# A change to a kernel

A Trainium2 kernel in raw Bass. Each change is traced through the code before it is run; then its result is given, and at the end why.

## The inputs

From the reference program:

~~~python
kernel_name = 'mk_flamingo_gated_d1_seqx_r4_3ae2ac'
~~~

The reference program's inputs, by name, type and shape:

~~~text
x: float32 [8, 512, 256]
ctx_1024: float32 [8, 512, 256]
g_xattn: float32 [1]
g_ffn: float32 [1]
L0_xattn_Wq: float32 [256, 256]
L0_xattn_bq: float32 [256]
L0_xattn_Wk: float32 [256, 256]
L0_xattn_bk: float32 [256]
L0_xattn_Wv: float32 [256, 256]
L0_xattn_bv: float32 [256]
L0_xattn_Wo: float32 [256, 256]
L0_xattn_bo: float32 [256]
L0_ffn_clip_x: float32 [1]
L0_ffn_clip_down: float32 [1]
L0_ffn_w_gate: float32 [704, 256]
L0_ffn_w_up: float32 [704, 256]
L0_ffn_w_down: float32 [256, 704]
~~~

## The kernel

This version passes the check below. Parts that the changes do not touch are left out, as marked.

~~~python
from contextlib import ExitStack
import concourse.bass as bass
from concourse import mybir
F32 = mybir.dt.float32
BF16 = mybir.dt.bfloat16
I16 = mybir.dt.int16
ALU = mybir.AluOpType
ACT = mybir.ActivationFunctionType
AX = mybir.AxisListType
RMAX = bass.bass_isa.ReduceOp.max
P = 128
B, S, D, H = 8, 512, 256, 16
DK = D // H
NC = S // P
DC = D // P
CT = B * P
BANK = 512
# ... lines 18 to 41 left out
def bcast_rows(vec, n):
    return vec.rearrange("(a n) -> a n", a=1).to_broadcast([P, n])
# ... lines 44 to 51 left out
class Chain:
    def __init__(self, eng, sem):
        self.eng, self.sem, self.n = eng, sem, 0
    def __call__(self, ins):
        self.n += 1
        ins.then_inc(self.sem, 1)
        self.eng.wait_ge(self.sem, self.n)
KRING = 4
PARTS = 3
NT = NC * B
# ... lines 62 to 67 stand in the diff
    if even is not None:
        sp.dma_start(even[0:HALF], rows(k_stack, 2 * p)).then_inc(loaded, 16)
    if both is not None:
        for j in range(2):
            sp.dma_start(both[j * HALF:(j + 1) * HALF], rows(q_stack, 2 * p + j)).then_inc(loaded, 16)
    if odd is not None:
        sp.dma_start(odd[HALF:P], rows(k_stack, 2 * p + 1)).then_inc(loaded, 16)
def prepare(nc, sem, x, ctx_in, wq, bq, wk, bk, wv, bv, wg, wu, wd, k_stack, q_stack, keep):
    wT, wd_T, w_scale, wd_row = keep["wT"], keep["wd_T"], keep["w_scale"], keep["wd_row"]
    stacked, vpad, xb, cb, drow, drq = (keep[n] for n in ("stacked", "vpad", "xb", "cb", "drow", "drq"))
# ... lines 78 to 80 left out
    with ExitStack() as es:
        def sb(name, shape, dt=F32):
            return es.enter_context(nc.sbuf_tensor(name, shape, dt))
# ... lines 84 to 89 left out
        wq_s = sb("wq_s", [P, DC, D])
        wk_s = sb("wk_s", [P, DC, D])
        wv_s = sb("wv_s", [P, DC, D])
        bv_s = sb("bv_s", [P, D])
        rest = sb("rest", [P, UB, BANK])
        parts = sb("parts", [P, GB, 3, CT], BF16)
        wrow = sb("wrow", [P, 2 * IC, D])
        wrq = sb("wrq", [P, 2 * IC, D], BF16)
        wq_p = sb("wq_p", [P, DC, D])
        wk_p = sb("wk_p", [P, DC, D])
# ... lines 100 to 110 left out
        psT = es.enter_context(nc.psum_tensor("psT", [P, 2, BANK], F32))
        psP = es.enter_context(nc.psum_tensor("psP", [P, PSLOTS, BANK], F32))
        psV = es.enter_context(nc.psum_tensor("psV", [P, 2, BANK], F32))
        s = {n: sem(n) for n in (
            "wk_loaded", "wq_loaded", "b_loaded", "v_w_loaded", "ffn_w_loaded", "v_projected", "v_stored", "id_f", "id_b", "ones_set", "var_ready", "root_ready",
# ... lines 116 to 118 left out
        x_loaded = [sem(f"x_loaded{i}") for i in range(2)]
        c_loaded = [sem(f"c_loaded{i}") for i in range(2)]
# ... lines 121 to 153 left out
        with nc.Block() as block:
            @block.sync
            def _(sp):
                def load_ctx(c):
                    sp.dma_start(cb[:, c % 2], c_v[c]).then_inc(c_loaded[c % 2], 16)
                def load_x(c):
                    sp.dma_start(xb[:, c % 2], x_v[c]).then_inc(x_loaded[c % 2], 16)
# ... lines 161 to 169 left out
                sp.dma_start(bv_s[:], bcast_rows(bv, D)).then_inc(s["v_w_loaded"], 16)
                load_ctx(1)
                load_x(1)
                for i, w in enumerate((wg, wu)):
# ... lines 174 to 179 left out
                for c in range(NC):
# ... lines 181 to 184 left out
                    for g in range(GROUPS):
# ... lines 186 to 196 left out
                        h0 = dc * (H // DC)
                        for r in written:
                            sp.dma_start(stack[c, h0:h0 + H // DC, r * DK:(r + 1) * DK, :].rearrange("h d x -> d h x"),
# ... lines 200 to 203 left out
            def _(pool):
                pool.memset(ones[:], 1.0).then_inc(s["ones_set"], 1)
# ... lines 206 to 208 left out
                pool.memset(keep["zero_w"][:], 0.0).then_inc(s["zeros_set"], 1)
                for u in range(NC * UN):
                    g, n = u // 2, u % 2
                    col = slice(n * BANK, (n + 1) * BANK)
                    pool.wait_ge(s["part2_ready"], u + 1)
                    nc.gpsimd.tensor_tensor(parts[:, g % GB, 2, col], rest[:, u % UB, :], parts[:, g % GB, 1, col],
# ... lines 215 to 219 left out
                pool.memset(vpad.rearrange("p c b (r e d) -> p (c b r) e d", e=3, d=DK)[:, :, 1, :], 0.0
                            ).then_inc(s["v_zeroed"], 1)
            @block.tensor
            def _(pe):
# ... lines 224 to 244 left out
                def project(c, i):
# ... lines 246 to 255 left out
                    for kc in range(DC):
                        last = nc.tensor.matmul(psP[:, u % PSLOTS, :], w_p[:, kc, dc * P:(dc + 1) * P],
                                                aT[:, kc, n * BANK:(n + 1) * BANK],
                                                start=kc == 0, stop=kc == DC - 1)
                    last.then_inc(s["projected"], 1)
                def project_v(v):
                    c, b2 = v // (B // 2), v % (B // 2)
# ... lines 263 to 266 left out
                    for j in range(2):
                        b = 2 * b2 + j
                        for kc in range(DC):
                            last = nc.tensor.matmul(psV[:, v % 2, j * D:(j + 1) * D],
                                                    cT[:, c % 2, kc, b * P:(b + 1) * P], wv_s[:, kc, :],
                                                    start=kc == 0, stop=kc == DC - 1)
# ... lines 273 to 293 left out
                pe.wait_ge(s["ones_set"], 1)
# ... lines 295 to 312 left out
                pe.wait_ge(s["ones_set"], 1)
# ... lines 314 to 318 left out
            def _(act):
# ... lines 320 to 322 left out
                def copy_ctx(k):
# ... lines 324 to 328 left out
                    nc.scalar.activation(cT[:, c % 2, w // 2, (w % 2) * BANK:(w % 2 + 1) * BANK],
                                         psT[:, k % 2, :], ACT.Copy).then_inc(s["c_copied"], 1)
                def store_weights(t):
                    act.wait_ge(s["w_turned"], t + 1)
                    if t < 2 * IC:
                        nc.scalar.activation(
                            wT[:, t // IC, :, (t % IC) * P:(t % IC + 1) * P],
                            psT[:, t % 2, :].bitcast(BF16)[:, 0:2 * P].rearrange("p (c n) -> p c n", n=P),
                            ACT.Copy).then_inc(s["w_stored"], 1)
                    else:
                        nc.scalar.activation(wd_T[:, t - 2 * IC, :], psT[:, t % 2, :].bitcast(BF16)[:, 0:D],
                                             ACT.Copy).then_inc(s["w_stored"], 1)
                def second_part(u):
                    g, n = u // 2, u % 2
                    act.wait_ge(s["rest_ready"], u + 1)
                    nc.scalar.activation(parts[:, g % GB, 1, n * BANK:(n + 1) * BANK], rest[:, u % UB, :],
                                         ACT.Copy).then_inc(s["part2_ready"], 1)
                act.wait_ge(s["ones_set"], 1)
                nc.scalar.activation(warm[:], ones[:, 0:B], ACT.Sqrt).then_inc(s["warmed"], 1)
                def permute(w_p, w_s, loaded):
                    act.wait_ge(s[loaded], 16)
                    nc.scalar.activation(w_p[:].rearrange("p c (e d h) -> p (c e) d h", e=DC, d=DK),
                                         w_s[:].rearrange("p c (e h d) -> p (c e) d h", e=DC, d=DK),
                                         ACT.Copy).then_inc(s["w_permuted"], 1)
# ... lines 353 to 357 left out
                for c in range(NC):
                    for i in range(UN):
# ... lines 360 to 366 left out
                        nc.scalar.activation(parts[:, g % GB, 0, n * BANK:(n + 1) * BANK], psP[:, u % PSLOTS, :],
# ... lines 368 to 384 left out
                nc.scalar.activation(wd_row[:], psT[:, 0, 0:D], ACT.Copy).then_inc(s["w_stored"], 1)
            @block.vector
            def _(dve):
                step = Chain(dve, s["chain"])
                def variance(c):
                    xc = xb[:, c % 2]
                    dve.wait_ge(x_loaded[c % 2], 16 * (c // 2 + 1))
# ... lines 392 to 410 left out
                def copy_x(k):
# ... lines 412 to 415 left out
                    nc.vector.tensor_copy(xT[:, c % 2, w // 2, (w % 2) * BANK:(w % 2 + 1) * BANK],
                                          psT[:, k % 2, :]).then_inc(s["x_copied"], 1)
                def store_v(v):
                    c, b2 = v // (B // 2), v % (B // 2)
# ... lines 420 to 422 left out
                    for j in range(2):
                        last = nc.vector.tensor_tensor(
                            vpad[:, c, 2 * b2 + j, :].rearrange("p (r e d) -> p r e d", e=3, d=DK)[:, :, 0:3:2, :],
                            psV[:, v % 2, j * D:(j + 1) * D].rearrange("p (r e d) -> p r e d", e=2, d=DK),
# ... lines 427 to 465 left out
                for c in range(NC):
                    for i in range(UN):
# ... lines 468 to 473 left out
                        nc.vector.scalar_tensor_tensor(
                            out=rest[:, u % UB, :], in0=psP[:, u % PSLOTS, :], scalar=(bk_s, bq_s)[m][:, dc:dc + 1],
                            in1=parts[:, g % GB, 0, n * BANK:(n + 1) * BANK], op0=ALU.add, op1=ALU.subtract
# ... lines 477 to 492 left out
def maxima(nc, sem, k_stack, q_stack, keep):
    shift, stacked = keep["shift"], keep["stacked"]
    LANES = 2
# ... lines 496 to 499 left out
    COUPLES = H // 2
    with ExitStack() as es:
        def head_tile(name):
            return es.enter_context(nc.sbuf_tensor(name, [P, NC, CT], BF16))
# ... lines 504 to 506 left out
        copies = es.enter_context(nc.sbuf_tensor("copies", [P, RING, COPIED, LANES * S], BF16))
        spare = es.enter_context(nc.sbuf_tensor("spare_exp", [P, 1], F32))
        high = es.enter_context(nc.sbuf_tensor("high", [P, NC, LANES * S], BF16))
        ps = es.enter_context(nc.psum_tensor("ps_max", [P, NC, LANES * S], F32))
        even_loaded, odd_loaded = ([sem(f"{n}{i}") for i in range(2)] for n in ("even_loaded", "odd_loaded"))
        scored, copied, direct, updated, tiles_zeroed, folded = (
            sem(n) for n in ("max_scored", "max_copied", "max_direct", "max_updated", "tiles_zeroed", "max_folded"))
        with nc.Block() as block:
            @block.sync
            def _(sp):
                for p in range(COUPLES):
                    if p >= 2:
                        sp.wait_ge(scored, 2 * (p - 1) * UNITS)
# ... lines 520 to 528 left out
                sp.wait_ge(scored, (H - 2) * UNITS)
                for h in range(H):
# ... lines 531 to 534 left out
            def _(pe):
                for g in range(H * GROUPS):
# ... lines 537 to 547 left out
                    for kc in range(NC):
                        if g and kc == COPIED:
                            pe.wait_ge(direct, g)
                        elif g:
                            pe.wait_ge(copied, g * COPIED + (kc + 1 - COPIED))
                        for j in range(LANES):
                            b = bp * LANES + j
                            last = nc.tensor.matmul(
                                ps[:, kc, j * S:(j + 1) * S], k_head[:, kc, b * P:(b + 1) * P],
                                q_both[p % 2].rearrange("p c (b q) -> p c b q", q=P)[:, :, b, :], start=True, stop=True)
                        last.then_inc(scored, 1)
            @block.gpsimd
            def _(pool):
                zeros = (k_odd[0], slice(0, HALF)), (k_even[1], slice(HALF, P)), (k_odd[1], slice(0, HALF))
                for n, (tile, rows) in enumerate(zeros):
# ... lines 563 to 566 left out
            def _(act):
                for g in range(H * GROUPS):
                    if g > RING:
                        act.wait_ge(updated, g - RING)
                    for kc in range(COPIED):
                        act.wait_ge(scored, g * NC + (kc + 1))
                        dst = copies[:, g % RING, kc, :] if g else high[:, kc, :]
                        nc.scalar.activation(dst, ps[:, kc, :], ACT.Copy).then_inc(copied, 1)
                nc.scalar.activation(spare[:], keep["zero_w"][:, 0:1], ACT.Exp)
            @block.vector
            def _(dve):
                for g in range(H * GROUPS):
                    dve.wait_ge(scored, g * NC + NC)
                    if g == 0:
                        nc.vector.tensor_copy(high[:, COPIED, :], ps[:, COPIED, :]).then_inc(direct, 1)
                        continue
                    dve.wait_ge(direct, g)
                    nc.vector.tensor_tensor(high[:, COPIED, :], ps[:, COPIED, :], high[:, COPIED, :], ALU.max
# ... lines 585 to 590 left out
                dve.wait_ge(updated, GROUPS * H - 1)
                dve.wait_ge(direct, GROUPS * H)
                nc.vector.tensor_tensor(shift[:], high[:, :, 0:S], high[:, :, S:2 * S], ALU.max).then_inc(folded, 1)
def store_sums(sp, rows_out, out_s, stored, some=range(B)):
    for b in some:
        rows = slice(32 * (b % (B // 2)), 32 * (b % (B // 2) + 1))
        sp.dma_start(rows_out[:, :, b, :].rearrange("a (r p) q -> p (a r) q", p=32),
                     out_s[rows, :].rearrange("p (r b q) -> p r b q", b=2, q=P)[:, :, b // (B // 2), :]).then_inc(stored, 16)
def attend(nc, sem, k_stack, q_stack, out_parts, ffn_small, x_first, keep):
    vpad, shift, ks, qs, out_s = keep["vpad"], keep["shift"], keep["ks"], keep["qs"], keep["out_s"]
    k_loaded, q_loaded, stored = keep["k_loaded"], keep["q_loaded"], keep["stored"]
    HB = B // 2
    STEPS = NC * H
    ALL = NC * STEPS
    PAIRS = H // 2
    CHUNK = NC * PAIRS
    ALL_PAIRS = NC * CHUNK
    LAG = 10
    RING = 11
    BLOCKS = 2 * B
    QP = P // 2
    SCORES = 3
    BO_STEPS = 5
    BANKS = 4
    BANK_HEADS = H // BANKS
    STORE_AT = 26
    BANK_PAIRS = BANK_HEADS // 2
    GATHER_AT = [LAG - PAIRS + BANK_PAIRS * (j + 1) for j in range(BANKS)]
    Q_STEPS = {STEPS - H + h + 2 * h // 3: h for h in range(H)}
    POOL_BLOCKS = (8, 14, 14, 13, 14, 13, 13, 13)
    END_BLOCKS = 6
    FIRST_GROUPS = ((0,), (1, 2), (3, 4), (5, 6), (7,))
    GROUPS = ((0, 1), (2, 3), (4, 5), (6,), (7,))
    def pool_share(p):
        return END_BLOCKS if p >= ALL_PAIRS - PAIRS else POOL_BLOCKS[p % PAIRS]
    def groups(r):
        for group in GROUPS if r else FIRST_GROUPS:
            p = r * PAIRS + group[0]
# ... lines 629 to 635 left out
    FIRST_PRESET = 4 * LAG + 4
    def preset(n):
        return n % 4 == 0 and FIRST_PRESET <= n < 4 * ALL_PAIRS
    def shift_at(qc, kc):
        return keep["shift"][:, kc, bass.ds(qc * P, P)].rearrange("p (a q) -> p a q", a=1)
    with ExitStack() as es:
        def sb(name, shape, dt=F32):
            return es.enter_context(nc.sbuf_tensor(name, shape, dt))
        e = sb("e", [P, RING, QP, BLOCKS, 2])
        partial = sb("partial", [P, QP, len(GROUPS) + 1, 2])
# ... lines 646 to 654 stand in the diff
                                       "bo_split"))
        def e_at(p, z0, z1):
            return e[:, p % RING, :, z0:z1, :]
        def by_pairs(vec, n):
            return vec.rearrange("p (q a i) -> p q a i", a=1, i=2).to_broadcast([P, QP, n, 2])
        with nc.Block() as block:
            @block.sync
            def _(sp):
                def chunk(qc, first, last):
                    for i in range(STEPS):
# ... lines 665 to 668 left out
                        sp.wait_ge(scored, qc * (2 * STEPS) + (2 * i + 2))
                        nxt = (i + KRING) % STEPS
                        sp.dma_start(ks[:, nxt % KRING, :], k_stack[nxt // H, nxt % H]
# ... lines 672 to 679 left out
                def store(qc, b):
                    if b == 0:
                        sp.wait_ge(gathered, BANKS * (qc + 1))
                    store_sums(sp, out_parts[bass.ds(qc, 1)], out_s, stored, (b,))
                wo, bo, *scalars = ffn_small
                sp.dma_start(out_s[:, 0:D], bcast_rows(bo, D)).then_inc(bo_loaded, 16)
                chunk(0, True, False)
                for qc in range(1, NC - 1):
                    chunk(qc, False, False)
                chunk(NC - 1, False, True)
# ... lines 690 to 701 stand in the diff
                    kc, h = i // H, i % H
                    n = qc * (2 * STEPS) + 2 * i + half
                    bank = ps[n % SCORES]
                    if half == 0:
                        pe.wait_ge(k_loaded[i % KRING], (qc * (STEPS // KRING) + (i // KRING + 1)) * 16)
                        if kc == 0:
                            pe.wait_ge(q_loaded[h], (qc + 1) * 16)
                    if n >= SCORES:
                        pe.wait_ge(exped, n - SCORES + 1)
                    if preset(n):
                        pe.wait_ge(shift_set, (n - FIRST_PRESET) // 4 + 1)
                    else:
                        nc.tensor.matmul(bank[:], minus[:], shift_at(qc, kc).to_broadcast([P, HB, P]),
                                         start=True, stop=False, skip_group_check=True)
                    for j in range(HB):
                        b = half * HB + j
                        last = nc.tensor.matmul(bank[:, j * P:(j + 1) * P], ks[:, i % KRING, b * P:(b + 1) * P],
                                                qs[:, h, b * P:(b + 1) * P], start=False, stop=j == HB - 1,
                                                skip_group_check=True)
                    last.then_inc(scored, 1)
                def times_v(p):
                    pe.wait_ge(pool_scaled, p + 1)
                    pe.wait_ge(dve_scaled, p + 1)
# ... lines 725 to 740 stand in the diff
                    for j in range(CHUNK):
                        for half in range(4):
                            scores(qc, 2 * j + half // 2, half % 2)
                        if LAG <= j < LAG + PAIRS and (j - LAG) % BANK_PAIRS == 0:
                            bank = (j - LAG) // BANK_PAIRS
                            if not first:
                                pe.wait_ge(gathered, BANKS * (qc - 1) + bank + 1)
                            clear(bank)
                        if j >= LAG or not first:
                            times_v(qc * CHUNK + j - LAG)
# ... lines 751 to 764 stand in the diff
                        if p >= RING:
                            act.wait_ge(multiplied, p - RING + 1)
                        for half in range(4):
                            n = 4 * p + half
                            act.wait_ge(scored, n + 1)
                            nc.scalar.activation(
                                e_at(p, half * HB, (half + 1) * HB).rearrange("p q z i -> p z q i"),
                                ps[n % SCORES][:].rearrange("p (z q i) -> p z q i", z=HB, i=2),
                                ACT.Exp, scale=DK ** -0.5).then_inc(exped, 1)
                            if preset(n + SCORES - 1):
                                act.wait_ge(exped, n)
                                nc.scalar.activation(ps[(n - 1) % SCORES][:].rearrange("p (b q) -> p b q", q=P),
                                                     shift_at((p + 1) // CHUNK, (p + 1) % CHUNK // PAIRS).to_broadcast([P, HB, P]),
                                                     ACT.Copy, scale=-1.0).then_inc(shift_set, 1)
                        if j in GATHER_AT and not first:
                            if j == GATHER_AT[0]:
                                if qc >= 2:
                                    act.wait_ge(stored, 16 * B * (qc - 1))
                                else:
                                    act.wait_ge(bo_split, BO_STEPS)
# ... lines 785 to 792 left out
            def _(pool):
                def split_bias():
                    step = Chain(pool, bo_split)
                    left, parts = out_s[:, 0:D], keep["bo_parts"]
                    mid, low = slice(32, 64), slice(64, 96)
                    pool.wait_ge(bo_loaded, 16)
                    step(nc.gpsimd.tensor_copy(parts[:], left[0:96]))
                    nc.gpsimd.tensor_tensor(left[mid], left[mid], parts[mid], ALU.subtract)
                    step(nc.gpsimd.tensor_tensor(left[low], left[low], parts[low], ALU.subtract))
                    nc.gpsimd.tensor_copy(parts[mid], left[mid])
# ... lines 803 to 808 stand in the diff
                    if p % PAIRS == 0:
                        pool.wait_ge(recip_ready, r + 1)
                    share = pool_share(p)
                    part = e_at(p, 0, share)
                    nc.gpsimd.tensor_tensor(part, part, by_pairs(recip[:, r % 2, :], share), ALU.mult
                                            ).then_inc(pool_scaled, 1)
            @block.vector
            def _(dve):
                def scale(p):
                    r = p // PAIRS
                    if p % PAIRS == 0:
                        dve.wait_ge(recip_copied, r + 1)
                    share = pool_share(p)
                    part = e_at(p, share, BLOCKS)
                    nc.vector.tensor_tensor(part, part, by_pairs(recip_v[:, (r % 2) * P:(r % 2 + 1) * P], BLOCKS - share),
                                            ALU.mult).then_inc(dve_scaled, 1)
                def add_up(p, n, k):
                    dve.wait_ge(exped, 4 * (p + n))
# ... lines 827 to 829 left out
                def invert(r, n):
# ... lines 831 to 836 left out
                    if r >= 2:
                        dve.wait_ge(pool_scaled, (r - 1) * PAIRS)
                    nc.vector.reciprocal(recip[:, r % 2, :], summed[:]).then_inc(recip_ready, 1)
                    dve.wait_ge(recip_ready, r + 1)
                    nc.vector.tensor_copy(recip_v[:, (r % 2) * P:(r % 2 + 1) * P], recip[:, r % 2, :]
                                          ).then_inc(recip_copied, 1)
                for r in range(NC * NC):
                    for k, (p, n) in enumerate(groups(r)):
                        if r:
                            if k == 0:
                                dve.wait_ge(sum_done, groups_before(r) + r)
                            if p % PAIRS < PAIRS - 1:
                                for i in range(n):
                                    scale(p + i - PAIRS)
                                if p % PAIRS + n == PAIRS - 1:
                                    scale(p + n - PAIRS)
                        add_up(p, n, k)
# ... lines 854 to 862 stand in the diff
    PAIRS = B // 2
    PAIR_ITEMS = 2 * IC - 1
    ITEMS = NB // 2 * PAIR_ITEMS
    def first_item(n):
        return n // 2 * PAIR_ITEMS + (n % 2) * (IC - 1)
    def items_of(n):
# ... lines 869 to 874 left out
    with ExitStack() as es:
        def sb(name, shape, dt=F32):
            return es.enter_context(nc.sbuf_tensor(name, shape, dt))
# ... lines 878 to 881 left out
        x2 = sb("x2", [P, NT, D])
        xn = sb("xn", [P, NT, D])
        xmax = sb("xmax", [P, NB])
        amax = sb("amax", [P, 4])
        x_scale = sb("x_scale", [P, 3])
        h_scale = sb("h_scale", [P, 3])
        hmax = sb("hmax", [P, NB // 2 * PAIR_ITEMS // 2])
# ... lines 889 to 895 stand in the diff
        x_loaded = keep["x_loaded"]
        written = sem("f_written")
        turning = ExitStack()
        psX = turning.enter_context(nc.psum_tensor("psX", [P, DC, BANK], F32))
        def turn(pe, n, m):
            if n >= NB:
                return
            if n:
                pe.wait_ge(s["rounded"], DC * (n - 1) + m + 1)
            for k in range(TB):
                last = nc.tensor.transpose(psX[:, m, k * P:(k + 1) * P], xn[:, n * TB + k, m * P:(m + 1) * P], ident_f[:])
            last.then_inc(s["xn_turned"], 1)
# ... lines 908 to 914 stand in the diff
            rstd = sb1("rstd4", [P, NT])
            nbias = sb1("nbias", [P, NT])
            spare = sb1("spare", [P, 1])
            SLOTS = 5
            psY = e1.enter_context(nc.psum_tensor("psY", [P, SLOTS, BANK], F32))
            psS = e1.enter_context(nc.psum_tensor("psS", [P, 4, BANK // 4], F32))
            ve, tmp, newton = psS[:, 0, 0:NT], psS[:, 1, 0:NT], psS[:, 2, 0:NT]
            with nc.Block() as block:
                @block.sync
                def _(sp):
                    for c in range(NC):
                        if c:
                            sp.dma_start(x2[:, c * B:(c + 1) * B, :], x_v[c]).then_inc(x_loaded[c], 16)
                        else:
                            store_sums(sp, out_parts[NC - 1:NC], keep["out_s"], keep["stored"])
                        if c == 1:
                            sp.wait_ge(keep["stored"], 16 * B * NC)
                            sp.dma_start(oT[:, NC - 1], out_parts[NC - 1].rearrange("(m p) b q -> p m (b q)", p=P)
# ... lines 933 to 939 stand in the diff
                        t = slice(2 * n, 2 * n + 2)
                        if n % PAIRS == 0:
                            pool.wait_ge(x_loaded[c], 16)
                        pool.wait_ge(s["y_scaled"], n + 1)
                        nc.gpsimd.tensor_tensor(x2[:, t, :], xn[:, t, :], x2[:, t, :] if c else keep["x_first"][:, t, :],
                                                ALU.add).then_inc(s["x2_ready"], 1)
                    pool.wait_ge(s["xmax_ready"], 1)
# ... lines 947 to 969 stand in the diff
                        turn(pe, 0, m)
                    pe.wait_ge(s["y_scaled"], NT // 2)
                    pe.wait_ge(s["xmax_ready"], 1)
                    spin(nc, 3, psY[:, 0, :], wT[:, 0, 0, 0:P], wT[:, 0, 0, 0:BANK])
                @block.scalar
                def _(act):
                    act.wait_ge(keep["small_loaded"], 16 * 5)
                    nc.scalar.activation(tanh_g[:], gates[:, 0:2], ACT.Tanh).then_inc(s["tanh_ready"], 1)
# ... lines 978 to 984 stand in the diff
                    def root_of(c):
                        act.wait_ge(s["var_ready"], c + 1)
                        t = slice(c * B, (c + 1) * B)
                        nc.scalar.activation(root[:, t], ve[:, t], ACT.Sqrt).then_inc(s["root_ready"], 1)
                    def normal(n):
                        act.wait_ge(s["shift_ready"], n // 2 + 1)
# ... lines 991 to 994 left out
                    for c in range(NC):
                        for b2 in range(PAIRS):
                            scaled(c * PAIRS + b2)
                            if c and b2 == 1:
# ... lines 999 to 1007 left out
                def _(dve):
                    step = Chain(dve, s["chain1"])
                    def statistics(n):
                        dve.wait_ge(s["x2_ready"], n + 1)
# ... lines 1012 to 1020 left out
                    def scale_and_shift(c):
# ... lines 1022 to 1030 left out
                        nc.vector.scalar_tensor_tensor(out=nbias[:, t], in0=mv[:, t, 0], scalar=-1.0, in1=newton[:, t],
                                                       op0=ALU.mult, op1=ALU.mult).then_inc(s["shift_ready"], 1)
# ... lines 1033 to 1037 left out
                    for c in range(NC):
                        for b2 in range(PAIRS):
                            statistics(c * PAIRS + b2)
                            if b2 == 1 and c:
                                scale_and_shift(c - 1)
                        variance(c)
                        if c == NC - 1:
                            dve.wait_ge(s["exp_ready"], 1)
# ... lines 1046 to 1051 left out
                    for k in range((NB - 1) * TB, NT):
# ... lines 1053 to 1065 left out
        with ExitStack() as e2:
            xi = e2.enter_context(nc.sbuf_tensor("xi", [P, 2, DC, BANK], I16))
            xqT = e2.enter_context(nc.sbuf_tensor("xqT", [P, 2, DC, BANK], BF16))
            sil = e2.enter_context(nc.sbuf_tensor("sil", [P, SB, BANK], F32))
            up = e2.enter_context(nc.sbuf_tensor("up", [P, 2, BANK], F32))
            ones_row = e2.enter_context(nc.sbuf_tensor("ones_row", [1, P], F32))
            top = e2.enter_context(nc.sbuf_tensor("top", [1, 1], F32))
            psG = e2.enter_context(nc.psum_tensor("psG", [P, GB, BANK], F32))
            psU = e2.enter_context(nc.psum_tensor("psU", [P, UB, BANK], F32))
            turned_max, spread_max = (psX[:, i, :] for i in range(2))
# ... lines 1076 to 1090 left out
            with nc.Block() as block:
                @block.scalar
                def _(act):
                    def rounds(n, m):
# ... lines 1095 to 1099 left out
                        nc.scalar.activation(xi[:, n % 2, m], psX[:, m], ACT.Copy, scale=x_scale[:, 2:3]
# ... lines 1101 to 1103 left out
                    for n in range(NB):
                        for i, k in enumerate(items_of(n)):
# ... lines 1106 to 1111 left out
                            if by_pool(k):
# ... lines 1113 to 1115 left out
                                nc.scalar.activation(up[:, m % 2, :], psU[:, k % UB, :], ACT.Copy,
# ... lines 1117 to 1132 left out
                def _(dve):
# ... lines 1134 to 1139 left out
                    def part_max(part):
                        wait_product(dve, 2 * part + 1)
                        return nc.vector.tensor_reduce(hmax[:, part:part + 1], hs[:, 2 * part:2 * part + 2], AX.XY, ALU.max,
# ... lines 1143 to 1145 left out
                    for n in range(NB):
                        for i, k in enumerate(items_of(n)):
                            j = tile_of(k)
                            if not by_pool(k):
                                dve.wait_ge(s["sil_ready"], k + 1)
                                nc.vector.scalar_tensor_tensor(
                                    out=hs[:, k, :], in0=psU[:, k % UB, :],
# ... lines 1153 to 1168 left out
                def _(pool):
                    pool.memset(ones_row[:], 1.0).then_inc(s["ones_row_set"], 1)
                    for k in range(ITEMS):
                        if by_pool(k):
                            m = counts(k)[1]
                            pool.wait_ge(s["u_ready"], m + 1)
                            nc.gpsimd.tensor_tensor(hs[:, k, :], up[:, m % 2, :], sil[:, k % SB, :],
                                                    ALU.mult).then_inc(s["h_pool"], 1)
                @block.tensor
                def _(pe):
                    spin(nc, 4, psG[:, 1, :], wT[:, 0, 0, 0:P], wT[:, 0, 0, 0:BANK])
                    for n in range(NB):
                        pe.wait_ge(s["xqT_ready"], n + 1)
                        for i, k in enumerate(items_of(n)):
# ... lines 1183 to 1206 left out
                    spin(nc, 12, psX[:, 1, :], wT[:, 0, 0, 0:P], wT[:, 0, 0, 0:BANK])
# ... lines 1208 to 1214 left out
        turning.close()
        with ExitStack() as e3:
            RING = 2 * PAIR_ITEMS
            hq = e3.enter_context(nc.sbuf_tensor("hq", [P, RING, BANK], BF16))
            hi = e3.enter_context(nc.sbuf_tensor("hi", [P, PAIR_ITEMS, BANK], I16))
# ... lines 1220 to 1224 left out
            psD = e3.enter_context(nc.psum_tensor("psD", [P, 4, 2 * BANK], F32))
            with nc.Block() as block:
                @block.scalar
                def _(act):
                    for n in range(NB):
                        if n >= 2:
                            act.wait_ge(s["hq_ready"], n - 1)
                        for a, z in halves(n):
                            nc.scalar.activation(hi[:, in_ring(a, z, PAIR_ITEMS)], hs[:, a:z], ACT.Copy,
                                                 scale=h_scale[:, 2:3]).then_inc(s["h_rounded"], 1)
                @block.vector
                def _(dve):
# ... lines 1237 to 1241 left out
                    def scaled(n, half):
# ... lines 1243 to 1245 left out
                        nc.vector.tensor_tensor(
                            xn[:, t, :], psD[:, n % 4, half * BANK:(half + 1) * BANK].rearrange("p (t d) -> p t d", d=D),
                            row[:].rearrange("p (a d) -> p a d", a=1).to_broadcast([P, HALF, D]), ALU.mult
# ... lines 1249 to 1271 left out
                def _(pe):
                    spin(nc, 6, psD[:, 3, 0:BANK], wd_T[:, 0, 0:P], wd_T[:, 0:2, :])
                    for n in range(NB):
# ... lines 1275 to 1277 left out
                        for t in range(TB):
                            for j in range(IC - 1):
                                k = (halves(n)[0][0] + j) % RING
                                nc.tensor.matmul(psD[:, n % 4, t * D:(t + 1) * D], hq[:, k, t * P:(t + 1) * P],
# ... lines 1282 to 1284 left out
                            last = nc.tensor.matmul(psD[:, n % 4, t * D:(t + 1) * D], hq[rows, k, t * P:(t + 1) * P],
# ... lines 1286 to 1296 left out
def flamingo_block(nc, x, ctx_in, g_x, g_f, wq, bq, wk, bk, wv, bv, wo, bo, clip_x, clip_d, wg, wu, wd, out):
    k_stack = nc.dram_tensor("k_stack", [NC, H, P, CT], BF16, kind="Internal").ap()
    q_stack = nc.dram_tensor("q_stack", [NC, H, P, CT], BF16, kind="Internal").ap()
    out_parts = nc.dram_tensor("out_parts", [NC, D, B, P], F32, kind="Internal").ap()
    with ExitStack() as ctx:
        def sem(name):
            return ctx.enter_context(nc.semaphore(name))
        def sb(name, shape, dt):
            return ctx.enter_context(nc.sbuf_tensor(name, shape, dt))
        V_LEN = (H // 2) * 3 * DK
        sizes = (("qs", H * CT // 2), ("vpad", NC * B * V_LEN), ("ks", KRING * CT // 2), ("out_s", 4 * BANK))
        arena = sb("arena", [P, NT // TB * IC * BANK], F32)
# ... lines 1309 to 1312 left out
        assert at <= NT // TB * IC * BANK
        tokens = piece["qs"].rearrange("p (m i b d) -> p m i b d", m=2, i=2, d=D)
        keep = {
            "wT": sb("wT", [P, 2, DC, IC * P], BF16),
            "wd_T": sb("wd_T", [P, IC, D], BF16),
            "w_scale": sb("w_scale", [P, 2 * IC + DC], F32),
            "wd_row": sb("wd_row", [P, D], F32),
# ... lines 1320 to 1325 stand in the diff
            "out_s": piece["out_s"],
            "xb": tokens[:, 0], "cb": tokens[:, 1],
            "drow": piece["out_s"][:, 0:DC * I].rearrange("p (c n) -> p c n", n=I),
            "drq": piece["ks"].bitcast(BF16)[:, 0:DC * I].rearrange("p (c n) -> p c n", n=I),
            "oT": piece["qs"].rearrange("p (c m x) -> p c m x", c=NC, m=DC),
            "k_first": piece["qs"][:, 0:B * D].bitcast(BF16).rearrange("p (c x) -> p c x", c=NC),
            "q_first": piece["qs"][:, 2 * B * D:3 * B * D].bitcast(BF16).rearrange("p (c x) -> p c x", c=NC),
            "hs": arena[:].rearrange("p (k x) -> p k x", x=BANK),
            "k_loaded": [sem(f"k_loaded{i}") for i in range(KRING)],
            "q_loaded": [sem(f"q_loaded{h}") for h in range(H)],
            "o_loaded": [sem(f"o_loaded{c}") for c in range(NC)],
            "small_loaded": sem("small_loaded"),
            "x_first": piece["ks"].rearrange("p (b d) -> p b d", d=D),
            "x_loaded": [sem(f"x_again{c}") for c in range(NC)],
            "stored": sem("stored"),
        }
        with ExitStack() as att:
            keep["shift"] = att.enter_context(nc.sbuf_tensor("shift", [P, NC, S], BF16))
            keep["minus"] = att.enter_context(nc.sbuf_tensor("minus", [P, P], BF16))
            keep["zero_w"] = att.enter_context(nc.sbuf_tensor("zero_w", [P, P], BF16))
            keep["stacked"] = [sem(f"stacked{i}") for i in range(GB)]
            keep["first_loaded"] = sem("first_loaded")
            keep["k_copied"] = [sem(f"k_copied{c}") for c in range(NC)]
            keep["q_copied"] = [sem(f"q_copied{c}") for c in range(NC)]
            prepare(nc, sem, x, ctx_in, wq, bq, wk, bk, wv, bv, wg, wu, wd, k_stack, q_stack, keep)
            maxima(nc, sem, k_stack, q_stack, keep)
            attend(nc, sem, k_stack, q_stack, out_parts, (wo, bo, g_x, g_f, clip_x, clip_d),
                   x[:, 0:P, :].rearrange("b p d -> p b d"), keep)
        ffn(nc, sem, x, out_parts, out, keep)
_INS = ["x", "ctx_1024", "g_xattn", "g_ffn", "L0_xattn_Wq", "L0_xattn_bq", "L0_xattn_Wk", "L0_xattn_bk",
        "L0_xattn_Wv", "L0_xattn_bv", "L0_xattn_Wo", "L0_xattn_bo", "L0_ffn_clip_x", "L0_ffn_clip_down",
        "L0_ffn_w_gate", "L0_ffn_w_up", "L0_ffn_w_down"]
def kernel(**inputs):
    import numpy as _np
    import concourse.bacc as _bacc
    from concourse import mybir as _mybir
# ... lines 1362 to 1364 left out
    for name in _INS:
        a = _np.ascontiguousarray(inputs[name])
        arrays[f"in_{name}_dram"] = a
        args.append(nc.dram_tensor(f"in_{name}_dram", a.shape, _mybir.dt.from_np(a.dtype), kind="ExternalInput").ap())
    out = nc.dram_tensor("out_dram", (B, S, D), F32, kind="ExternalOutput").ap()
# ... lines 1370 to 1372 left out
~~~

## The check

Each version is built for the chip and then run in the instruction-level simulator with its race detector on. The run must end, and the outputs must be finite and agree with the reference within bounds. A version can fail by a data race, a semaphore race, a deadlock, NaN or inf, wrong values, a read of memory that it has not written, or a refusal by the build. The simulator fills memory that was never written with NaN and refuses most reads of bytes that still belong to an earlier tile.

## Change 1, to the kernel above

~~~diff
--- before.py
+++ after.py
@@ -62,6 +62,7 @@
 TB = 4
 GB = 3
 HALF = P // 2
+EARLY_ITEMS = 4
 def load_pair(sp, p, k_stack, q_stack, even, odd, both, loaded):
     def rows(stack, h):
         return stack[:, h, 0:HALF, :].rearrange("c p x -> p c x")
@@ -646,9 +647,12 @@
         summed = sb("summed", [P, P])
         recip = sb("recip", [P, 2, P])
         minus, zero_w = keep["minus"], keep["zero_w"]
-        ps = [es.enter_context(nc.psum_tensor(f"ps_att{i}", [P, BANK], F32)) for i in range(SCORES)]
-        recip_v = es.enter_context(nc.psum_tensor("recip_v", [P, BANK], F32))
-        acc = es.enter_context(nc.psum_tensor("acc", [P, 4 * BANK], F32))
+        def bank(name):
+            return es.enter_context(nc.psum_tensor(name, [P, BANK], F32))
+        acc = [bank("acc0"), bank("acc1")]
+        ps = [bank(f"ps_att{i}") for i in range(SCORES)]
+        recip_v = bank("recip_v")
+        acc += [bank("acc2"), bank("acc3")]
         (scored, exped, sum_done, recip_ready, recip_copied, pool_scaled, dve_scaled, multiplied,
          gathered, shift_set, bo_loaded, bo_split) = (sem(n) for n in ("scored", "exped", "sum_done", "recip_ready",
                                        "recip_copied", "pool_scaled", "dve_scaled", "multiplied", "gathered", "shift_set", "bo_loaded",
@@ -690,12 +694,13 @@
                 sp.dma_start(keep["wo_s"][:], wo.rearrange("(c p) n -> p c n", p=P)).then_inc(keep["small_loaded"], 16)
                 for j, g in enumerate(scalars):
                     sp.dma_start(keep["gates"][:, j:j + 1], bcast_rows(g, 1)).then_inc(keep["small_loaded"], 16)
-                sp.wait_ge(scored, 2 * ALL)
-                sp.dma_start(keep["x_first"], x_first).then_inc(keep["x_loaded"][0], 16)
                 for c in range(NC - 1):
+                    sp.wait_ge(scored, 2 * (ALL - H + H // NC * (c + 1)))
                     sp.wait_ge(stored, 16 * B * (c + 1))
                     sp.dma_start(keep["oT"][:, c], out_parts[c].rearrange("(m p) b q -> p m (b q)", p=P)
                                  ).then_inc(keep["o_loaded"][c], 16)
+                sp.wait_ge(scored, 2 * ALL)
+                sp.dma_start(keep["x_first"], x_first).then_inc(keep["x_loaded"][0], 16)
             @block.tensor
             def _(pe):
                 def scores(qc, i, half):
@@ -725,16 +730,16 @@
                     kc, pair = p % CHUNK // PAIRS, p % PAIRS
                     for odd in range(2):
                         for b in range(B):
-                            col = (pair * 2 + b // HB) * P
+                            col = (pair % BANK_PAIRS * 2 + b // HB) * P
                             grp = 32 * (b % HB)
                             v_col = pair * 3 * DK + DK * odd
                             z = odd * B + b
-                            last = nc.tensor.matmul(acc[grp:grp + 32, col:col + P], vpad[:, kc, b, v_col:v_col + 32],
+                            last = nc.tensor.matmul(acc[pair // BANK_PAIRS][grp:grp + 32, col:col + P], vpad[:, kc, b, v_col:v_col + 32],
                                                     e_at(p, z, z + 1), start=False, stop=False,
                                                     skip_group_check=True)
                     last.then_inc(multiplied, 1)
                 def clear(j):
-                    nc.tensor.matmul(acc[:, j * BANK:(j + 1) * BANK], zero_w[:],
+                    nc.tensor.matmul(acc[j][:], zero_w[:],
                                      zero_w[:, 0:1].to_broadcast([P, BANK]), start=True, stop=False,
                                      skip_group_check=True)
                 def chunk(qc, first):
@@ -751,14 +756,23 @@
                 chunk(0, True)
                 for qc in range(1, NC):
                     chunk(qc, False)
-                for p in range(ALL_PAIRS - LAG, ALL_PAIRS):
+                pe.wait_ge(keep["ones_set"], 1)
+                pe.wait_ge(bo_split, BO_STEPS)
+                pe.wait_ge(keep["small_loaded"], 16 * 5)
+                pe.wait_ge(exped, 4 * ALL_PAIRS)
+                pe.wait_ge(keep["o_loaded"][0], 16)
+                for n, p in enumerate(range(ALL_PAIRS - LAG, ALL_PAIRS)):
+                    if n < SCORES:
+                        project_item(nc, n, ps[n], keep)
                     times_v(p)
+                pe.wait_ge(dve_scaled, ALL_PAIRS)
+                project_item(nc, SCORES, recip_v, keep)
             @block.scalar
             def _(act):
                 def gather(qc, j):
                     act.wait_ge(multiplied, (qc + 1) * CHUNK - PAIRS + BANK_PAIRS * (j + 1))
                     part = slice(j * BANK, (j + 1) * BANK)
-                    nc.scalar.activation(out_s[:, part], acc[:, part], ACT.Copy).then_inc(gathered, 1)
+                    nc.scalar.activation(out_s[:, part], acc[j][:], ACT.Copy).then_inc(gathered, 1)
                 def chunk(qc, first):
                     for j in range(CHUNK):
                         p = qc * CHUNK + j
@@ -803,6 +817,7 @@
                     step(nc.gpsimd.tensor_copy(parts[low], left[low]))
                     step(nc.gpsimd.tensor_tensor(left[low], left[low], parts[low], ALU.subtract))
                     step(nc.gpsimd.tensor_copy(parts[low], left[low]))
+                pool.memset(keep["ones_w"][:], 1.0 / 32).then_inc(keep["ones_set"], 1)
                 split_bias()
                 for p in range(ALL_PAIRS):
                     r = p // PAIRS
@@ -854,9 +869,20 @@
                     invert(r, len(list(groups(r))))
                 for p in range(ALL_PAIRS - PAIRS, ALL_PAIRS):
                     scale(p)
+def project_item(nc, n, bank, keep):
+    ones_w, bo_parts, oT, wo_s = keep["ones_w"], keep["bo_parts"], keep["oT"], keep["wo_s"]
+    c, b2 = n // (B // 2), n % (B // 2)
+    nc.tensor.matmul(bank[:], ones_w[:], bo_parts[:].rearrange("p (a d) -> p a d", a=1).to_broadcast([PARTS * 32, 2, D]),
+                     start=True, stop=False, skip_group_check=True)
+    for j in range(2):
+        b = 2 * b2 + j
+        for m in range(DC):
+            last = nc.tensor.matmul(bank[:, j * D:(j + 1) * D], oT[:, c, m, b * P:(b + 1) * P], wo_s[:, m, :],
+                                    start=False, stop=m == DC - 1, skip_group_check=True)
+    last.then_inc(keep["y_ready"], 1)
 def ffn(nc, sem, x, out_parts, out, keep):
     wT, wd_T, w_scale, wd_row = keep["wT"], keep["wd_T"], keep["w_scale"], keep["wd_row"]
-    wo_s, bo_parts, gates, oT, hs = keep["wo_s"], keep["bo_parts"], keep["gates"], keep["oT"], keep["hs"]
+    gates, oT, hs = keep["gates"], keep["oT"], keep["hs"]
     x_v = x.rearrange("b (c p) d -> c p b d", p=P)
     o_v = out.rearrange("b (c p) d -> c p b d", p=P)
     NB = NT // TB
@@ -889,7 +915,7 @@
         gscale = sb("gscale", [P, 2 * IC])
         row = sb("row", [P, D])
         s = {n: sem("f_" + n) for n in (
-            "exp_ready", "tanh_ready", "ones_set", "y_scaled", "y_ready", "x2_ready", "shift_ready",
+            "exp_ready", "tanh_ready", "y_scaled", "x2_ready", "shift_ready",
             "xn_ready", "var_ready", "root_ready", "xmax_ready", "xmax_all", "rounded", "xn_turned",
             "xqT_ready", "gu_ready", "sil_ready", "u_ready", "h_dve", "h_pool", "hmax_ready", "hmax_turned", "top_ready", "ones_row_set", "id_f", "hmax_all", "h_rounded",
             "hq_ready", "down_ready", "down_used", "sum_ready", "chain1", "chain2")}
@@ -908,7 +934,6 @@
         with ExitStack() as e1:
             def sb1(name, shape, dt=F32):
                 return e1.enter_context(nc.sbuf_tensor(name, shape, dt))
-            ones_w = sb1("ones_w", [PARTS * 32, P], BF16)
             stats = sb1("stats4", [P, NT, 6])
             mv = sb1("mv4", [P, NT, 2])
             root = sb1("root4", [P, NT])
@@ -933,7 +958,6 @@
                                          ).then_inc(keep["o_loaded"][NC - 1], 16)
                 @block.gpsimd
                 def _(pool):
-                    pool.memset(ones_w[:], 1.0 / 32).then_inc(s["ones_set"], 1)
                     add_identity(pool, ident_f[:], 1.0, s["id_f"])
                     for n in range(NT // 2):
                         c = n // PAIRS
@@ -947,23 +971,13 @@
                     nc.gpsimd.partition_all_reduce(amax[:, 1:2], amax[:, 0:1], P, RMAX).then_inc(s["xmax_all"], 1)
                 @block.tensor
                 def _(pe):
-                    pe.wait_ge(s["ones_set"], 1)
-                    pe.wait_ge(keep["small_loaded"], 16 * 5)
-                    for n in range(NT // 2):
-                        c, b2 = n // PAIRS, n % PAIRS
+                    for n in range(EARLY_ITEMS, NT // 2):
+                        c = n // PAIRS
                         if n >= SLOTS:
                             pe.wait_ge(s["y_scaled"], n - SLOTS + 1)
-                        nc.tensor.matmul(psY[:, n % SLOTS, :], ones_w[:], bo_parts[:].rearrange("p (a d) -> p a d", a=1)
-                                         .to_broadcast([PARTS * 32, 2, D]), start=True, stop=False, skip_group_check=True)
-                        if b2 == 0:
+                        if n % PAIRS == 0:
                             pe.wait_ge(keep["o_loaded"][c], 16)
-                        for j in range(2):
-                            b = 2 * b2 + j
-                            for m in range(DC):
-                                last = nc.tensor.matmul(psY[:, n % SLOTS, j * D:(j + 1) * D],
-                                                        oT[:, c, m, b * P:(b + 1) * P], wo_s[:, m, :], start=False,
-                                                        stop=m == DC - 1, skip_group_check=True)
-                        last.then_inc(s["y_ready"], 1)
+                        project_item(nc, n, psY[:, n % SLOTS, :], keep)
                     pe.wait_ge(s["id_f"], 2)
                     pe.wait_ge(s["xn_ready"], 1)
                     for m in range(DC):
@@ -978,7 +992,7 @@
                     nc.scalar.activation(minus_exp[:], gates[:, 2:4], ACT.Exp, scale=-1.0).then_inc(s["exp_ready"], 1)
                     act.wait_ge(s["tanh_ready"], 1)
                     def scaled(n):
-                        act.wait_ge(s["y_ready"], n + 1)
+                        act.wait_ge(keep["y_ready"], n + 1)
                         nc.scalar.activation(xn[:, 2 * n:2 * n + 2, :],
                                              psY[:, n % SLOTS, :].rearrange("p (a d) -> p a d", a=2), ACT.Copy,
                                              scale=tanh_g[:, 0:1]).then_inc(s["y_scaled"], 1)
@@ -1320,6 +1334,9 @@
             "wo_s": sb("wo_s", [P, DC, D], F32),
             "bo_parts": sb("bo_parts", [PARTS * 32, D], BF16),
             "gates": sb("gates", [P, 4], F32),
+            "ones_w": sb("ones_w", [PARTS * 32, P], BF16),
+            "ones_set": sem("ones_w_set"),
+            "y_ready": sem("y_ready"),
             "vpad": piece["vpad"].rearrange("p (c b n) -> p c b n", b=B, n=V_LEN),
             "ks": piece["ks"].bitcast(BF16).rearrange("p (k x) -> p k x", k=KRING),
             "qs": piece["qs"].bitcast(BF16).rearrange("p (h x) -> p h x", h=H),
~~~

### Trace

1. The diff, hunk by hunk.
 - `EARLY_ITEMS = 4` is new.
 - PSUM in `attend` becomes eight one-bank tensors: acc0, acc1, ps_att0..2, recip_v, acc2, acc3.
 - SP: the `oT` loads of c = 0..2 move before the `x_first` load, each behind its own `scored` wait.
 - PE: `times_v` and `clear` index `acc` as a list.
 - PE tail: five waits, then `project_item` for items 0..2 into `ps[n]` and item 3 into `recip_v`.
 - ACT: `gather` reads `acc[j][:]`. Pool: `ones_w` is set at the start of `attend`.
 - `project_item` is a new function. `ffn` drops its own `ones_w`, two semaphores and the bodies of items 0..3; ACT waits on `keep["y_ready"]`.
 - `keep` gains `ones_w` (256 bytes per partition), `ones_set`, `y_ready`.

2. Banks. In stack order, `attend` holds acc0=0, acc1=1, ps=2,3,4, recip_v=5, acc2=6, acc3=7. `ffn` takes `psX` (two banks, 0-1), `psY` (five, 2-6), `psS` (`[P, 4, 128]` F32 = 2 KiB, bank 7). So `psY` slots 0..3 are banks 2,3,4,5, which are ps[0], ps[1], ps[2] and recip_v. Items 0..3 therefore lie where `psY[:, n % SLOTS, :]` reads them. Does anything overwrite those banks before ACT reads? In `ffn`, item 4 goes to slot 4 (bank 6); item 5 returns to slot 0 only after `y_scaled` >= 1; item 8 takes slot 3 after `y_scaled` >= 4. The `spin` into `psY[:, 0, :]` follows `y_scaled` >= 16. The bytes are physically written, although through another tensor name; the match rests on stack-order placement.

3. The acc split. BANK_HEADS = 4 and BANK_PAIRS = 2. Pair 0: acc[0], columns 0 and 128. Pair 3: acc[1], columns (1*2+0)*128 = 256 and 384. Pair 7: acc[3], up to 512. Each matches the old flat column. `clear(j)` covers one bank and `gather` copies it to `out_s[:, j*512:(j+1)*512]`. The locals named `bank` in `scores` and in the PE's `chunk` do not disturb the outer function, whose calls finish first.

4. The `oT` load over `qs`. `oT` and `qs` are both `piece["qs"]`, 8192 floats: 2048 per c and 512 per head, so c covers heads 4c..4c+3. In the last chunk the last read of head h is global step 256-16+h. Head 3 is finished when `scored` reaches 2*(240+3+1) = 488; the wait gives 2*(256-16+4*1) = 488. For c = 2, head 11 needs 2*252 = 504, and the wait gives 504. TensorE matmuls complete in program order (the Trainium skill, TensorE page), so the count covers all earlier reads. The DRAM side keeps `stored` >= 128, 256, 384. `x_first` overwrites `ks` and keeps `scored` >= 512, which is all of the scores.

5. Can the new PE waits hang? `small_loaded` needs 80: one `wo_s` load plus four scalars at 16 each, issued on SP after its last chunk. All scores precede the wait on PE, so SP is not held. `bo_split` needs 5: `split_bias` has step calls on the first copy, the low subtract, the low copy, the low subtract and the low copy, which is five.
 `exped` needs 512. ACT at p = 127 waits for `multiplied` >= 127-11+1 = 117. Inside its chunks PE has run `times_v` through p = 127-10 = 117, so `multiplied` reaches 118. ACT can finish every exp. The earlier gathers need at most (3*32-8+8) = 96 multiplied for chunk 2, also met.
 `o_loaded[0]` needs `scored` 488 and the first chunk's stores, both before that point. No cycle.

6. Writes into `ps[n]`. ACT reads these banks in its exps and also writes presets there. `exped` >= 512 is the count after the last exp, and ACT is strict FIFO; each preset is moreover waited for by PE through `shift_set`. Items 0..2 therefore find banks 2..4 idle. The tail's `times_v` writes acc only, while ACT's late gathers read acc, behind `multiplied`. No bank is shared with the projections.

7. Item 3 in `recip_v`. DVE writes it in `invert` and reads it in `scale`. PE waits for `dve_scaled` >= 128; the last increment comes from the last `scale`, after every copy into the tensor. Closed for RAW, WAR and bank conflict.

8. The operands of the early items. `ones_w`: Pool memset, `ones_set`, PE wait. `bo_parts`: could the uncounted `tensor_copy(parts[mid], left[mid])` be unfinished? It precedes three counted steps. The GPSIMD reference has each Q7 core take instructions in order, and an instruction completes only when all eight cores have answered; the final counted step cannot complete before the mid copy's cores have passed it. This also covers the ordering of mid against PE. `wo_s` is behind `small_loaded`, and oT[0] behind its load; items 0..3 all have c = n//4 = 0.

9. The accumulation group. The bias matmul has start=True over [P, 512], K = 96 from `ones_w` [96,128] and `bo_parts` broadcast [96,2,256]. It clears and sets the bank's bits, so the four start=False fp32 matmuls add. This is the removed block's arithmetic. Old scores bits in the bank do not matter.

10. Counting in `ffn`. `y_ready` is 4 on entry; items 4..15 raise it to 16, and `scaled(n)` waits for n+1. The o_loaded waits come at n = 4, 8, 12 for c = 1, 2, 3. The removed waits on ones and small loads were already met by PE in `attend`.

11. SBUF. The arena pieces total 8192+12288+2048+2048 = 24576 floats, so IC must be at least 6, and the size of `attend` rules out more. `attend` in bytes: arena 98304, e 90112, partial/summed/recip 4608, keep tensors about 12900, shift/minus/zero_w 4608: about 210530. With 256 more it is about 210790, under about 212,800.
 The third `ffn` stage: arena 98304 + keep 12896 + x2/xn 65536 + named small tiles about 1312 + hq 22528 + hi 11264 = 211840, plus `ones_w` 256 = 212096. That leaves about 700 bytes for the unseen lines 878-881 and 1220-1224; a 512-byte `ident_f` would fit. The sums for `prepare` and `maxima` cannot be formed.

12. Weighing. No printed line gives a race, a hang or a wrong index. The riskiest new access is item 3's write to `recip_v`, closed by `pe.wait_ge(dve_scaled, ALL_PAIRS)`, with the bank hand-over to `psY` closed by the allocation order. What remains is the tight SBUF in stages partly left out, a possible build refusal. The forecast is a pass.

Verdict before the run: it passes the check (chance of passing: 83 in 100).

### Result

The version read memory that it had not written, or went out of bounds.

~~~text
RuntimeError: Attempt to read data for psum tensor psY (id: 14) accessed memory that's potentially conflicting with
  - ps_att0 (line 651, 
~~~

## Trying a fix

The message refuses a read through `psY` (id 14) of bytes in conflict with `ps_att0`; its list is cut after that name. Step 2 computed the banks correctly but let the bytes pass between tensor names. `project_item(nc, n, ps[n], keep)` writes items 0..2 through `ps_att0`..`ps_att2`, and item 3 goes to `recip_v`. `ffn` then allocates `psY`, skips these items by `range(EARLY_ITEMS, NT // 2)`, and `scaled(0)` reads slot 0, which `psY` never wrote. Slots 1..3 share the slip. One repair is to keep one `psY` alive from the early write to the read. Since `psX` lies below it and outlives it, both are allocated after `maxima`, in that order, and `attend` takes seven banks from them. Projecting again in `ffn` would undo the change.

~~~diff
--- before.py
+++ after.py
@@ -648,10 +648,9 @@
         recip = sb("recip", [P, 2, P])
         minus, zero_w = keep["minus"], keep["zero_w"]
-        def bank(name):
-            return es.enter_context(nc.psum_tensor(name, [P, BANK], F32))
-        acc = [bank("acc0"), bank("acc1")]
-        ps = [bank(f"ps_att{i}") for i in range(SCORES)]
-        recip_v = bank("recip_v")
-        acc += [bank("acc2"), bank("acc3")]
+        psX, psY = keep["psX"], keep["psY"]
+        acc3 = es.enter_context(nc.psum_tensor("acc3", [P, BANK], F32))
+        ps = [psY[:, i, :] for i in range(SCORES)]
+        recip_v = psY[:, SCORES, :]
+        acc = [psX[:, 0, :], psX[:, 1, :], psY[:, SCORES + 1, :], acc3]
         (scored, exped, sum_done, recip_ready, recip_copied, pool_scaled, dve_scaled, multiplied,
          gathered, shift_set, bo_loaded, bo_split) = (sem(n) for n in ("scored", "exped", "sum_done", "recip_ready",
@@ -922,6 +921,5 @@
         x_loaded = keep["x_loaded"]
         written = sem("f_written")
-        turning = ExitStack()
-        psX = turning.enter_context(nc.psum_tensor("psX", [P, DC, BANK], F32))
+        turning, psX = keep["turning"], keep["psX"]
         def turn(pe, n, m):
             if n >= NB:
@@ -942,5 +940,6 @@
             spare = sb1("spare", [P, 1])
             SLOTS = 5
-            psY = e1.enter_context(nc.psum_tensor("psY", [P, SLOTS, BANK], F32))
+            e1.enter_context(keep["y_banks"])
+            psY = keep["psY"]
             psS = e1.enter_context(nc.psum_tensor("psS", [P, 4, BANK // 4], F32))
             ve, tmp, newton = psS[:, 0, 0:NT], psS[:, 1, 0:NT], psS[:, 2, 0:NT]
@@ -1367,4 +1366,7 @@
             prepare(nc, sem, x, ctx_in, wq, bq, wk, bk, wv, bv, wg, wu, wd, k_stack, q_stack, keep)
             maxima(nc, sem, k_stack, q_stack, keep)
+            keep["turning"], keep["y_banks"] = ExitStack(), ExitStack()
+            keep["psX"] = keep["turning"].enter_context(nc.psum_tensor("psX", [P, DC, BANK], F32))
+            keep["psY"] = keep["y_banks"].enter_context(nc.psum_tensor("psY", [P, 5, BANK], F32))
             attend(nc, sem, k_stack, q_stack, out_parts, (wo, bo, g_x, g_f, clip_x, clip_d),
                    x[:, 0:P, :].rearrange("b p d -> p b d"), keep)
~~~

Items 0..3 are now written and read through the same `psY`, so the refused read has an owner that wrote it. PSUM stays at 2 + 5 + 1 banks in `attend` and in the first `ffn` stage; `psY` closes with `e1` and `psX` with `turning`, leaving room for the later stages. The risks are the PSUM tensors outliving the SBUF tensors of `att`, the unstopped groups left in `psX`, and a later fault that was hidden. A pass is likelier. Chance of passing: 80 in 100.

The patched version passed the check.

The run confirms that a `psY` kept open from `attend` into `ffn` ends the refusal, and that neither the unstopped groups in `psX` nor the longer-lived PSUM tensors trouble the check; nothing was run on a chip. The patch only quiets the check: under stack placement every access keeps its bank and its order, and only the tensor names and lifetimes differ. It adds no wait and keeps the early projection of items 0 to 3. It gives up independent sizing: the literal 5 in `flamingo_block` has to match `SLOTS` and `SCORES + 2`.

## Why change 1 failed

The deciding rule stands in the check's text: the simulator "refuses most reads of bytes that still belong to an earlier tile". Ownership follows the tensor, not the bank number. Before the change, `ffn`'s own PE loop wrote every item through the same `psY` that ACT reads.

A chip has no tensor names. The banks coincide under stack placement, the increment is on the last matmul, and ACT waits on `y_ready`.

On a chip. Only the checker objects to this; by the code and the pages no harm to the result on a chip follows (not run).

The trace in hindsight. Step 2 went wrong. It reached the exact place and wrote "The bytes are physically written, although through another tensor name; the match rests on stack-order placement", having asked only whether anything overwrites the banks. It took equal addresses for a legal read and did not apply the check's stated rule on an earlier tile's bytes. The printed code was enough to see that the early slots have no writer under the name that ACT reads.

Step 12 repeated the error by calling the hand-over "closed by the allocation order"; that order produces the overlap which the simulator refuses. Step 10's count of `y_ready` is right, but the wait orders the read without giving `psY` ownership.

Recounted, these figures hold: the `scored` waits 488 and 504, `exped` 512, `multiplied` 118 against 117, and 24576 arena floats. The SBUF worry in step 11 was not the reported failure, and the patched version fitted and passed.

To carry over. When a change moves a producer into an earlier allocation scope, check that the consumer reads through the same tensor and that it stays open across both scopes. Matching bank numbers do not satisfy this simulator.
